# A change to a kernel

A Trainium2 kernel in raw Bass. Each change is traced through the code before it is run; then its result is given, and at the end why.

## The inputs

The reference program's inputs, by name, type and shape:

~~~text
x: float32 [16, 56, 128]
ctx_1024: float32 [16, 1500, 128]
L0_xattn_Wq: float32 [128, 128]
L0_xattn_bq: float32 [128]
L0_xattn_Wk: float32 [128, 128]
L0_xattn_bk: float32 [128]
L0_xattn_Wv: float32 [128, 128]
L0_xattn_bv: float32 [128]
L0_xattn_Wo: float32 [128, 128]
L0_ffn_w_gate: float32 [384, 128]
L0_ffn_w_up: float32 [384, 128]
L0_ffn_w_down: float32 [128, 384]
L1_xattn_Wq: float32 [128, 128]
L1_xattn_Wk: float32 [128, 128]
L1_xattn_Wv: float32 [128, 128]
L1_xattn_gru_wih: float32 [384, 128]
L1_xattn_gru_whh: float32 [384, 128]
L1_xattn_gru_bih: float32 [384]
L1_xattn_gru_bhh: float32 [384]
L1_xattn_slot_norm_w: float32 [128]
L1_xattn_input_norm_w: float32 [128]
L1_ffn_Wg: float32 [8, 128, 512]
L1_ffn_Wu: float32 [8, 128, 512]
L1_ffn_Wd: float32 [8, 512, 128]
~~~

## The kernel

This version passes the check below. Parts that the changes do not touch are left out, as marked.

~~~python
from contextlib import ExitStack
import numpy as np
import concourse.bass as bass
from concourse import mybir
F32 = mybir.dt.float32
F16 = mybir.dt.float16
I32 = mybir.dt.int32
ALU = mybir.AluOpType
ACT = mybir.ActivationFunctionType
AX = mybir.AxisListType
D = 128
BATCH = 16
TOK = 56
T = BATCH * TOK
HALF = T // 2
CTX = 1500
CH = 125
NCH = CTX // CH
HEADS, HD = 16, 8
GROUPS = 4
GH = HEADS // GROUPS
GR = GH * HD
GW = GH * TOK
COLS = HEADS * TOK
MAXT = COLS // 128
KCOLS = 500
NK = CTX // KCOLS
# ... lines 28 to 30 left out
W_SCALE = 8.0
SHIFT_SCALE = 64.0
# ... lines 33 to 50 left out
def wait(engine, semaphore, value):
    if isinstance(value, int) and value <= 0:
        return
    engine.wait_ge(semaphore, value)
# ... lines 55 to 58 left out
def build(nc, dram, out):
    with ExitStack() as ctx:
        def sbuf(name, shape, dt=F32, stack=ctx):
            return stack.enter_context(nc.sbuf_tensor(name, shape, dt))
        def sem(name):
            return ctx.enter_context(nc.semaphore(name))
        ps = ctx.enter_context(nc.psum_tensor("ps", [128, 8, 512], F32))
        MAXB, OUTB, MISC = 4, 6, 7
# ... lines 67 to 70 left out
        ctx_hi = sbuf("ctx_hi", [128, BATCH, CTX], F16)
        ctx_lo = sbuf("ctx_lo", [128, BATCH, CTX], F16)
# ... lines 73 to 76 left out
        sd = sbuf("sd", [128, GW])
        rstd = sbuf("rstd", [128, GW])
        row_sq = sbuf("row_sq", [CH, BATCH, NCH])
        w0T = sbuf("w0T", [128, 9, 128])
        ident32 = sbuf("ident32", [128, 128])
# ... lines 82 to 90 stand in the diff
        wv_hi = sbuf("wv_hi", [128, 128], F16, stack=sa)
        wv_lo = sbuf("wv_lo", [128, 128], F16, stack=sa)
        bq_rep = sbuf("bq_rep", [3 * GR, GROUPS], stack=sa)
        bias_qkv = sbuf("bias_qkv", [128, 3], stack=sa)
        bk_scaled = sbuf("bk_scaled", [128, 1], stack=sa)
        head_mask = sbuf("head_mask", [128, HEADS], stack=sa)
        slot_mask = sbuf("slot_mask", [3 * GR, GH], stack=sa)
# ... lines 98 to 104 stand in the diff
        qdiag = [sbuf(f"qdiag{p}", [128, COLS], F16, stack=sa) for p in range(2)]
        q_rep = sbuf("q_rep", [3 * GR, GROUPS, T], F16, stack=sa)
        q_hi = sbuf("q_hi", [128, T], F16, stack=sa)
        v_aug = [sbuf(f"v_aug{p}", [128, NCH, GROUPS, VAUG], stack=sa) for p in range(2)]
        probs = [sbuf(f"probs{p}", [128, COLS], stack=sa) for p in range(3)]
        out_raw = sbuf("out_raw", [128, BATCH, GW], stack=sa)
        tile_max = sbuf("tile_max", [128, MAXT, NK], stack=sa)
        early = out_raw[:].rearrange("p b w -> p (b w)")
        normed = early[:, 0:T]
# ... lines 114 to 125 stand in the diff
        rms_inv = sbuf("rms_inv", [CH, BATCH, NCH])
        row_scale = sbuf("row_scale", [CH, BATCH, NCH])
# ... lines 128 to 151 left out
        query_hi = sbuf("query_hi", [128, T], F16, stack=sc)
        query_lo = sbuf("query_lo", [128, T], F16, stack=sc)
# ... lines 154 to 162 left out
        first_square = sbuf("first_square", [128, GW], stack=sc)
# ... lines 164 to 178 left out
        silu, hidden = ([ffn32[:, 2 * W1 + HALF * (RING * k + i):][:, 0:HALF] for i in range(RING)] for k in range(2))
        w1_hi, w1_lo = ([ffn16[:, W1 * (3 * k + i):][:, 0:W1] for i in range(3)] for k in range(2))
        hidden_hi, hidden_lo = ([ffn16[:, 6 * W1 + HALF * (RING * k + i):][:, 0:HALF] for i in range(RING)] for k in range(2))
        x_hi, x_lo = (ffn16[:, 6 * W1 + HALF * 2 * RING + T * k:][:, 0:T] for k in range(2))
# ... lines 183 to 189 left out
        magic_ready, constants = sem("magic_ready"), sem("constants")
        ready = sem("ready")
        wk_split = sem("wk_split")
        ln_mean, ln_centred, ln_squared, ln_var, ln_sd, ln_rstd, ln_spread, ln_out = (
            sem("ln_" + n) for n in ("mean", "centred", "squared", "var", "sd", "rstd", "spread", "out"))
        q_ready, q_hi_done, q_lo_done = sem("q_ready"), sem("q_hi_done"), sem("q_lo_done")
        q_built, qdiag_built = sem("q_built"), sem("qdiag_built")
        k_ready, k_hi_done, k_lo_done = sem("k_ready"), sem("k_hi_done"), sem("k_lo_done")
        stack_loaded = [sem(f"stack_loaded{p}") for p in range(2)]
        v_ready, v_done = sem("v_ready"), sem("v_done")
        max_ready, max_done = sem("max_ready"), sem("max_done")
        neg_done, pair_hi_done, pair_done = sem("neg_done"), sem("pair_hi_done"), sem("pair_done")
# ... lines 202 to 220 left out
        c_scores, c_maxed, c_biased, c_exped, c_summed, c_inverted, c_weighted, c_attended = (
            sem("c_" + n) for n in ("scores", "maxed", "biased", "exped", "summed", "inverted", "weighted", "attended"))
# ... lines 223 to 232 left out
        h_ready, silu_done, hidden_done, h_hi_done, h_lo_done, h_used, x4_done = (
# ... lines 234 to 243 stand in the diff
        TENSOR_AT = dict(sums=15, turn=18, gates=19, means=24, spread=30, project=30)
        SCALAR_AT = dict(copy=15, tanh=16, cand=18, hi=26)
        VECTOR_AT = dict(rows=14, hidden=19, slots=20, root=24, normed=27, lo=28)
# ... lines 247 to 249 left out
        def schedule(half, it, slots, unit, stages, unit_last=False):
            for slot in slots:
                if unit is not None and not unit_last:
                    unit(slot)
                for offset, for_queries, work in stages:
# ... lines 255 to 260 left out
                    if pair < 0:
                        pair += PAIRS
                        if isinstance(it, int) and it == 0:
# ... lines 264 to 266 left out
                    if of_half < 0 or (for_queries and isinstance(of_it, int) and of_it == ITERS - 1):
                        continue
                    work((of_half * ITERS + of_it) * PAIRS + pair, (of_half * (ITERS - 1) + of_it) * PAIRS + pair, of_half, pair)
                if unit is not None and unit_last:
                    unit(slot)
        def iterations(engine, unit_of, stages, before_drain=None, unit_last=False):
# ... lines 273 to 278 left out
            if before_drain is not None:
# ... lines 280 to 283 left out
        PICKS = (MAXB, 2)
        PROJ = (MISC, MAXB)
        NORMS = [(xT[:], probs[0][:], probs[1][:], normed)] + 3 * [(xT[:], centred_b, squared_b, stream[:])]
        shift_psum = [ps[:, MAXB + p, :].bitcast(F16) for p in range(2)]
        def landed(b, p, dmas):
# ... lines 289 to 297 stand in the diff
            return t[:].unsqueeze(2).to_broadcast([128, 3 * FFN0 // WBLOCK, WBLOCK])
        def by_batches(engine, first, last, body):
            with engine.Fori(0, (last - first) // 2) as turn:
                b = turn * 2 + first
                body(b, first % 2)
# ... lines 303 to 310 stand in the diff
        later_list = [(slot_w[:], "slot_w"), (wv1[:], "wv1"), (wihT[:], "wihT"), (whhT[:], "whhT"), (norm_w[:], "norm_w"), (gru_b[:], "gru_b")]
        LATER = 16 * len(later_list)
        @block.sync
        def _(sp):
# ... lines 315 to 320 left out
            def stack(b, p):
                wait(sp, k_hi_done, NK * (b + 1))
                wait(sp, k_lo_done, NK * (b + 1))
# ... lines 324 to 330 stand in the diff
            load(0, 0)
            for dst, name in k_list:
                sp.dma_start(dst, dram[name]).then_inc(k_params, 16)
            for dst, name in param_list:
# ... lines 335 to 337 left out
            def turn(b, p):
                load(b + 2, p)
                stack(b, p)
                if isinstance(b, int) and b == 0:
# ... lines 342 to 345 left out
            by_batches(sp, 2, 14, turn)
# ... lines 347 to 371 left out
        def _(pool):
            def split(b, p):
                if not (isinstance(b, int) and b < 2):
                    pool.wait_ge(ctx_loaded[p], landed(b, p, 1))
                    nc.gpsimd.tensor_copy(ctx_hi[:, b, :], ctx32[:]).then_inc(ctx_split_hi, 1)
                pool.wait_ge(ctx_split_hi, b + 1)
                nc.gpsimd.tensor_tensor(ctx_lo[:, b, :], ctx32[:], ctx_hi[:, b, :], ALU.subtract).then_inc(ctx_split, 1)
            def plain_queries(b, p):
                wait(pool, max_ready, UNITS * (b - 1))
                nc.gpsimd.tensor_tensor(
                    qdiag[p][:].rearrange("p (h t) -> p h t", h=HEADS),
                    q_hi[:, bass.ts(b, TOK)].unsqueeze(1).to_broadcast([128, HEADS, TOK]),
                    head_mask[:].unsqueeze(2).to_broadcast([128, HEADS, TOK]), ALU.mult).then_inc(qdiag_built, 1)
            def stacked_queries(b, p):
                wait(pool, scores_ready, NCH * (b - 1))
                rows = 3 * GR
                for g in range(GROUPS):
                    last = nc.gpsimd.tensor_tensor(
                        qstack[p][0:rows, GW * g:GW * (g + 1)].rearrange("p (s t) -> p s t", s=GH),
# ... lines 391 to 426 left out
            by_batches(pool, 2, 14, turn)
# ... lines 428 to 432 left out
            nc.gpsimd.tensor_scalar(last_sig, last_sig, MAGIC_16, None, ALU.subtract).then_inc(pool_step, 1)
# ... lines 434 to 440 left out
            def unit_of(half, it):
                def unit(slot):
# ... lines 443 to 446 left out
                    if isinstance(it, int) and it == 0:
# ... lines 448 to 466 left out
            for u in range(UNITS_F):
# ... lines 468 to 470 left out
                nc.gpsimd.tensor_tensor(hidden_lo[i], hidden[i], hidden_hi[i], ALU.subtract).then_inc(h_lo_done, 1)
        @block.scalar
        def _(act):
# ... lines 474 to 477 left out
            def layernorm_sd(n):
                _, centred, squared, _ = NORMS[n]
                for h in range(2):
                    act.wait_ge(ln_centred, 2 * n + h + 1)
                    nc.scalar.activation(squared[:, bass.ts(h, HALF)], centred[:, bass.ts(h, HALF)], ACT.Square).then_inc(ln_squared, 1)
                act.wait_ge(ln_var, n + 1)
                wait(act, ln_rstd, n)
                nc.scalar.activation(sd[:], ps[:, 2, 0:GW], ACT.Sqrt, bias=eps_ln[:]).then_inc(ln_sd, 1)
            def exp(b, c):
                act.wait_ge(scores_ready, NCH * b + c + 1)
                wait(act, pv_done, NCH * b + c - 2)
                nc.scalar.activation(probs[c % 3][0:CH, :].rearrange("p (k w) -> p k w", k=2),
                                     score_tile(c)[0:CH], ACT.Exp,
# ... lines 491 to 500 stand in the diff
                wait(act, pv_done, NCH * (b - 1))
                src = ps[0:CH, MISC, :].rearrange("p (n r) -> p n r", r=GR)
# ... lines 503 to 514 stand in the diff
                if b == 0:
                    act.wait_ge(ready, 2)
                    layernorm_sd(0)
                    act.wait_ge(constants, 1)
                    k_high(0, 0, 0)
                    k_high(0, 0, 1)
            act.wait_ge(params, PARAMS)
            for i in range(2):
                act.wait_ge(q_ready, i + 1)
                nc.scalar.activation(q_hi[:, bass.ts(i, HALF)], ps[:, i, 0:HALF], ACT.Identity,
                                     bias=bias_qkv[:, 0:1]).then_inc(q_hi_done, 1)
            for i in range(2 * GROUPS):
                act.wait_ge(q_ready, i + 3)
                g, h = i // 2, i % 2
                nc.scalar.activation(q_rep[:, g, bass.ts(h, HALF)], ps[0:3 * GR, (2 + i) % 4, 0:HALF], ACT.Identity,
# ... lines 530 to 550 stand in the diff
            act.wait_ge(merged_ready, 1)
            nc.scalar.activation(to_query[:], ps[:, 6, 0:128], ACT.Copy, scale=norm_w[:, 0:1])
            nc.scalar.activation(to_gates[:], ps[:, 6, 128:512], ACT.Copy, scale=norm_w[:, 1:2]).then_inc(weighted, 1)
            for i in range(2 * F0 * 2):
                act.wait_ge(f_ready, i + 1)
                dst = (gate, up)[i // (2 * F0)]
                nc.scalar.copy(dst[:, i % (2 * F0) // 2, bass.ts(i % 2, HALF)], ps[:, i % 6, 0:HALF]).then_inc(f_copied, 1)
# ... lines 558 to 561 left out
            def rounded_here(n, k, t, done):
                act.wait_ge(scale_done, k + 1)
                nc.scalar.activation(t, t, ACT.Identity, bias=magic[:, 0:1], scale=q_inv[:, k:k + 1]).then_inc(act_step, 1)
                act.wait_ge(act_step, 2 * n + 1)
                nc.scalar.activation(t, t, ACT.Identity, bias=magic[:, 1:2]).then_inc(act_step, 1)
# ... lines 567 to 578 left out
            for h in range(2):
                act.wait_ge(first_ready, h + 1)
                nc.scalar.activation(query_hi[:, bass.ts(h, HALF)], ps[:, 6 + h, 0:HALF], ACT.Copy, scale=norm_w[:, 1:2]).then_inc(first_hi, 1)
# ... lines 582 to 584 left out
            def unit_of(half, it):
                def unit(slot):
                    b, k = divmod(slot, SLOTS)
                    n = (half * ITERS + it) * UNITS_C + b
                    if k == 0:
                        act.wait_ge(c_biased, n + 1)
                        if not (isinstance(n, int) and n < 4):
# ... lines 592 to 623 left out
            def silu_of(u):
                act.wait_ge(h_ready, u + 1)
                wait(act, hidden_done, u - RING + 1)
                nc.scalar.activation(silu[u % RING], ps[:, 2 * (u % 2), 0:HALF], ACT.Silu, scale=1.0 / W1_SCALE).then_inc(silu_done, 1)
# ... lines 628 to 637 left out
        def _(dve):
            def layernorm(n, after_squares=None, after_roots=None):
                src, centred, _, dst = NORMS[n]
                for h in range(2):
                    at = bass.ts(h, HALF)
                    dve.wait_ge(ln_mean, 2 * n + h + 1)
                    nc.vector.tensor_tensor(centred[:, at], src[:, at], ps[:, h, 0:HALF], ALU.subtract).then_inc(ln_centred, 1)
                if after_squares:
                    after_squares()
                dve.wait_ge(ln_sd, n + 1)
                nc.vector.reciprocal(rstd[:], sd[:]).then_inc(ln_rstd, 1)
                if after_roots:
                    after_roots()
                for h in range(2):
# ... lines 652 to 661 stand in the diff
                    dve.wait_ge(max_ready, UNITS * b + u + 1)
                    if u == 0:
                        wait(dve, neg_done, b)
                    nc.vector.reduce_max(tile_max[:, u % MAXT, u // MAXT:u // MAXT + 1], ps[:, MAXB + (u + p) % 2, 0:KCOLS],
                                         AX.X).then_inc(max_done, 1)
# ... lines 667 to 678 stand in the diff
                nc.vector.tensor_copy(qstack[p][3 * GR:STACK_ROWS, :], shift_psum[p][3 * GR:STACK_ROWS, 0:COLS]).then_inc(shift_done, 1)
# ... lines 680 to 692 stand in the diff
            nc.vector.memset(magic[:, 1:2], -MAGIC).then_inc(magic_ready, 1)
            nc.vector.memset(ps[:, OUTB, :], 0.0).then_inc(ready, 1)
# ... lines 695 to 697 left out
            def step(instruction, semaphore, value):
                instruction.then_inc(semaphore, 1)
# ... lines 700 to 713 stand in the diff
            step(nc.vector.tensor_scalar(w0_scale[:], w0_scale[:], 1.0 / 7.0, 1e-12, ALU.mult, ALU.max), w0_step, 2)
            nc.vector.reciprocal(w0_inv[:], w0_scale[:]).then_inc(w0_step, 1)
            for i in range(2 * GROUPS):
                g, h = i // 2, i % 2
                dve.wait_ge(q_hi_done, i + 3)
                rows = slice(2 * GR, 3 * GR)
# ... lines 720 to 739 stand in the diff
                dve.wait_ge(ctx_split, BATCH)
                dve.wait_ge(row_sq_done, BATCH)
                nc.vector.reciprocal(a, ps[:, PICKS[h] + 1, 0:HALF]).then_inc(rden_done, 1)
                dve.wait_ge(rden_done, h + 1)
                nc.vector.tensor_tensor(b, ps[:, PICKS[h], 0:HALF], a, ALU.mult).then_inc(attn_done, 1)
                dve.wait_ge(attn_done, h + 1)
                nc.vector.tensor_scalar(a, b, bias_qkv[:, 2:3], None, ALU.add).then_inc(attn_bias_done, 1)
            normalise(0)
            evacuate_output(15)
            for h in range(2):
# ... lines 750 to 752 left out
                nc.vector.tensor_tensor(xT[:, bass.ts(h, HALF)], xT[:, bass.ts(h, HALF)], ps[:, PROJ[h], 0:HALF], ALU.add).then_inc(x1_done, 1)
# ... lines 754 to 759 left out
            layernorm(1, row_norms)
# ... lines 761 to 765 left out
            def scale_of(k, parts):
                if parts > 1:
                    chain(nc.vector.reduce_max(amax[:, k:k + 1], amax_part[:, k, 0:parts], AX.X))
                nc.vector.tensor_scalar(amax_diag[:], ident32[:], (amax if parts > 1 else amax_part[:, :, 0])[:, k:k + 1], None, ALU.mult).then_inc(amax_diag_done, 1)
                dve.wait_ge(amax_spread, k + 1)
                chain(nc.vector.reduce_max(amax_all[:, k:k + 1], ps[:, 7, 0:128], AX.X))
# ... lines 772 to 774 left out
            def rounded(k, t, done, value):
                chain(nc.vector.tensor_scalar(t, t, q_inv[:, k:k + 1], MAGIC, ALU.mult, ALU.add))
                nc.vector.tensor_scalar(t, t, MAGIC, q_scale[:, k:k + 1], ALU.subtract, ALU.mult).then_inc(done, 1)
                dve.wait_ge(done, value)
            def part_max(k, i, t):
                chain(nc.vector.tensor_reduce(amax_part[:, k, i:i + 1], t, AX.X, ALU.max, apply_absolute_value=True))
            def copied_maxima(k, t):
                for i in range(2 * F0):
                    dve.wait_ge(f_copied, (k - 1) * 2 * F0 + i + 1)
                    part_max(k, i, t[:, i // 2, bass.ts(i % 2, HALF)])
# ... lines 785 to 795 left out
            for f in range(F0 - 1):
                dve.wait_ge(sig_done, f + 1)
                chain(nc.vector.tensor_scalar(sig[:, f, :], sig[:, f, :], MAGIC_16, MAGIC_16 + TOP_16, ALU.add, ALU.min))
                chain(nc.vector.scalar_tensor_tensor(out=gate[:, f, :], in0=sig[:, f, :], scalar=MAGIC_16, in1=gate[:, f, :], op0=ALU.subtract, op1=ALU.mult))
# ... lines 800 to 813 left out
            for h in range(2):
                dve.wait_ge(down_ready, h + 1)
                nc.vector.tensor_tensor(xT[:, bass.ts(h, HALF)], xT[:, bass.ts(h, HALF)], ps[:, h, 0:HALF], ALU.add).then_inc(x2_done, 1)
            dve.wait_ge(x2_done, 2)
            def first_mean_squares():
                dve.wait_ge(ln_rstd, 3)
                nc.vector.tensor_tensor(first_square[:], ps[:, 2, 0:GW], rstd[:], ALU.mult).then_inc(first_sq, 1)
                dve.wait_ge(first_sq, 1)
                nc.vector.tensor_tensor(first_square[:], first_square[:], rstd[:], ALU.mult).then_inc(first_sq, 1)
            layernorm(2, None, first_mean_squares)
# ... lines 824 to 830 left out
            nc.vector.tensor_tensor(halves_of(squared_b), halves_of(centred_b), ps[:, 4:6, 0:HALF], ALU.mult).then_inc(first_slots, 1)
            for h in range(2):
                dve.wait_ge(first_hi, h + 1)
                nc.vector.scalar_tensor_tensor(out=query_lo[:, bass.ts(h, HALF)], in0=ps[:, 6 + h, 0:HALF], scalar=norm_w[:, 1:2],
                                               in1=query_hi[:, bass.ts(h, HALF)], op0=ALU.mult, op1=ALU.subtract).then_inc(first_done, 1)
            dve.wait_ge(rms_inv_done, 2)
            def logits_shift(half, it, b):
# ... lines 838 to 842 left out
                nc.vector.tensor_reduce(c_max[i][:].rearrange("p (k c) -> p k c", k=2), wide, AX.X, ALU.max).then_inc(c_maxed, 1)
# ... lines 844 to 847 left out
            def weights(n, half, b):
# ... lines 849 to 851 left out
                nc.vector.reduce_sum(c_sum[i][:], c_prob[b % 4][:], AX.X).then_inc(c_summed, 1)
# ... lines 853 to 889 left out
            def new_slots(m, k, half, pair):
                slots = slots_of(half, pair)
                dve.wait_ge(cand_done, m + 1)
                step(nc.vector.tensor_tensor(t[:, 4, :], slots, t[:, 3, :], ALU.subtract), g_step, 4 * m + 3)
# ... lines 894 to 910 left out
            def query_low(m, k, half, pair):
                at = bass.ts(half * PAIRS + pair, PT)
                dve.wait_ge(qc_hi, k + 1)
                nc.vector.scalar_tensor_tensor(out=query_lo[:, at], in0=ps[:, QUERY, 256:256 + PT], scalar=norm_w[:, 1:2], in1=query_hi[:, at],
                                               op0=ALU.mult, op1=ALU.subtract).then_inc(qc_done, 1)
            iterations(dve, unit_of, [
                (VECTOR_AT["rows"], False, update_rows), (VECTOR_AT["hidden"], False, hidden_part), (VECTOR_AT["slots"], False, new_slots),
                (VECTOR_AT["slots"], True, slot_squares), (VECTOR_AT["root"], True, root_guess), (VECTOR_AT["normed"], True, normed_slots),
# ... lines 919 to 923 left out
            def weights_low(e):
                dve.wait_ge(w1_hi_done, e + 1)
                nc.vector.scalar_tensor_tensor(out=w1_lo[e % 3], in0=w1_f32[e % 2], scalar=W1_SCALE, in1=w1_hi[e % 3],
                                               op0=ALU.mult, op1=ALU.subtract).then_inc(w1_lo_done, 1)
# ... lines 928 to 930 left out
            layernorm(3, lambda: weights_high(0), lambda: weights_low(0))
# ... lines 932 to 934 left out
            nc.vector.tensor_tensor(x_lo, stream[:], x_hi, ALU.subtract).then_inc(x_lo_done, 1)
            for u in range(UNITS_F):
# ... lines 937 to 939 left out
                nc.vector.scalar_tensor_tensor(out=hidden[i], in0=silu[i], scalar=1.0 / W1_SCALE, in1=ps[:, 2 * (u % 2) + 1, 0:HALF],
# ... lines 941 to 946 left out
            for h in range(2):
                dve.wait_ge(h_used, UNITS_F)
                nc.vector.scalar_tensor_tensor(out=xT[:, bass.ts(h, HALF)], in0=ps[:, 4 + h, 0:HALF], scalar=1.0 / W1_SCALE,
                                               in1=xT[:, bass.ts(h, HALF)], op0=ALU.mult, op1=ALU.add).then_inc(x4_done, 1)
        @block.tensor
        def _(pe):
            def layernorm(n, after_variance=None):
                src, _, squared, _ = NORMS[n]
                for i in range(2):
                    nc.tensor.matmul(ps[:, i, 0:HALF], ones_mean[:], src[:, bass.ts(i, HALF)], start=True, stop=True).then_inc(ln_mean, 1)
                pe.wait_ge(ln_squared, 2 * (n + 1))
                for i in range(4):
                    last = nc.tensor.matmul(ps[32 * i:32 * i + 32, 2, 0:GW], ones_mean[:, 0:32], squared[:, bass.ts(i, GW)], start=True, stop=True)
                last.then_inc(ln_var, 1)
                if after_variance:
                    after_variance()
                pe.wait_ge(ln_rstd, n + 1)
                for i in range(4):
                    last = nc.tensor.matmul(ps[:, 3 + i // 2, bass.ts(i % 2, GW)], spread[:, i, :], rstd[:], start=True, stop=True)
                    if i % 2:
                        last.then_inc(ln_spread, 1)
            def keys(b, j):
                if j == 0:
                    wait(pe, ctx_split, b + 1)
                    wait(pe, v_done, NV * b)
                else:
                    pe.wait_ge(k_lo_done, NK * b + j)
                rhs_hi, rhs_lo = (t[:, b, bass.ts(j, KCOLS)] for t in (ctx_hi, ctx_lo))
                for i, (w, r) in enumerate(((wk_hi, rhs_hi), (wk_lo, rhs_hi), (wk_hi, rhs_lo))):
                    last = nc.tensor.matmul(ps[:, MISC, 0:KCOLS], w[:], r, start=(i == 0), stop=(i == 2))
                last.then_inc(k_ready, 1)
            def values(b, f):
                if f == 0:
                    pe.wait_ge(k_lo_done, NK * (b + 1))
                else:
                    pe.wait_ge(v_done, NV * b + f)
                for i in range(VCH):
                    l_hi, l_lo = (t[:, b, bass.ts(VCH * f + i, CH)] for t in (ctx_hi, ctx_lo))
                    for k, (l, w) in enumerate(((l_hi, wv_hi), (l_hi, wv_lo), (l_lo, wv_hi))):
                        last = nc.tensor.matmul(ps[0:CH, MISC, bass.ts(i, D)], l, w[:], start=(k == 0), stop=(k == 2))
                last.then_inc(v_ready, 1)
            def maxima(b, p, units):
                for u in units:
                    t, j = u % MAXT, u // MAXT
                    wait(pe, max_done, UNITS * b + u - 1)
                    if u == 0:
                        wait(pe, qdiag_built, b + 1)
                    if u == 1:
                        wait(pe, shift_done, b)
# ... lines 996 to 1020 stand in the diff
                    pe.wait_ge(q_built, b + 1)
                    pe.wait_ge(shift_done, b + 1)
                wait(pe, exp_done, NCH * b + c - 1)
                for g in range(GROUPS):
                    last = nc.tensor.matmul(ps[0:CH, 2 * (c % 2) + g // 2, bass.ts(g % 2, GW)],
                                            kstack[p][0:STACK_ROWS, g, bass.ts(c, CH)],
                                            qstack[p][0:STACK_ROWS, bass.ts(g, GW)], start=True, stop=True)
                last.then_inc(scores_ready, 1)
            def weigh(b, p, c):
                if c == 0:
                    wait(pe, out_done, b)
                    pe.wait_ge(v_done, NV * (b + 1))
                pe.wait_ge(exp_done, NCH * b + c + 1)
                three = (GH - 1) * TOK
                for g in range(GROUPS):
                    nc.tensor.matmul(ps[GR * g:GR * g + (GH - 1) * HD + 1, OUTB, 0:three], v_aug[p][0:CH, c, g, HD:],
                                     probs[c % 3][0:CH, GW * g:GW * g + three], start=(c == 0), stop=(c == NCH - 1),
                                     skip_group_check=True)
                for g in range(GROUPS):
                    last = nc.tensor.matmul(ps[GR * g:GR * g + HD + 1, OUTB, three:GW], v_aug[p][0:CH, c, g, 0:HD + 1],
                                            probs[c % 3][0:CH, GW * g + three:GW * (g + 1)], start=False,
                                            stop=(c == NCH - 1), skip_group_check=True)
                last.then_inc(pv_done, 1)
            def first_keys():
                pe.wait_ge(constants, 1)
                keys(0, 0)
            pe.wait_ge(first_params, 16 * len(first_list))
            layernorm(0, first_keys)
            keys(0, 1)
# ... lines 1050 to 1056 stand in the diff
                if i == 2:
                    pe.wait_ge(q_hi_done, 2)
                nc.tensor.matmul(ps[0:3 * GR, (2 + i) % 4, 0:HALF], wq_rep[:, g, :], normed[:, bass.ts(h, HALF)],
                                 start=True, stop=True).then_inc(q_ready, 1)
                if i == 1:
# ... lines 1062 to 1068 stand in the diff
                    for i in range(9):
                        last = nc.tensor.transpose(ps[:, i // 3, bass.ts(i % 3, 128)], w0[:, i // 3, bass.ts(i % 3, 128)], ident32[:])
# ... lines 1071 to 1084 stand in the diff
                                        start=(s == 0), stop=(s == GH - 1))
                if s == GH - 1:
                    last.then_inc(picked, 1)
# ... lines 1088 to 1102 stand in the diff
                for s in range(GH):
                    pick_rows(1, k, s)
# ... lines 1105 to 1107 left out
            layernorm(1)
# ... lines 1109 to 1119 left out
            for i in range(4 * F0):
# ... lines 1121 to 1124 left out
                nc.tensor.matmul(ps[:, i % 6, 0:HALF], w0T[:, 3 * m + i % (2 * F0) // 2, :], stream[:, bass.ts(i % 2, HALF)],
# ... lines 1126 to 1131 left out
            for h in range(2):
                for f in range(F0):
                    last = nc.tensor.matmul(ps[:, h, 0:HALF], w0T[:, 6 + f, :], gate[:, f, bass.ts(h, HALF)], start=(f == 0), stop=(f == F0 - 1))
                last.then_inc(down_ready, 1)
            pe.wait_ge(x2_done, 2)
            layernorm(2)
            pe.wait_ge(ln_out, 6)
            pe.wait_ge(first_inv, 2)
            for i in range(4):
                last = nc.tensor.matmul(ps[:, 4 + i // 2, bass.ts(i % 2, GW)], spread[:, i, :], first_square[:], start=True, stop=True)
# ... lines 1142 to 1144 left out
            for h in range(2):
                nc.tensor.matmul(ps[:, 6 + h, 0:HALF], to_query[:], squared_b[:, bass.ts(h, HALF)], start=True, stop=True).then_inc(first_ready, 1)
            pe.wait_ge(first_done, 1)
            def unit_of(half, it):
                def unit(slot):
                    b, k = divmod(slot, SLOTS)
                    n = (half * ITERS + it) * UNITS_C + b
                    if isinstance(n, int) and n == 1 and k == 0:
                        pe.wait_ge(first_done, 2)
                        pe.wait_ge(merged, 2)
                    if k == 0:
                        wait(pe, c_exped, n - 1)
                        if b % 2 == 0 and not (isinstance(it, int) and it == 0):
# ... lines 1158 to 1210 left out
            layernorm(3)
            def product(bank, w, w_at, x_high, x_low, first, last):
# ... lines 1213 to 1216 left out
            def hidden_of(u):
# ... lines 1218 to 1223 left out
                product(ps[:, 2 * h + 1, 0:HALF], e % 3, FFN1 + 128 * f, x_hi[:, at], x_lo[:, at], True, True).then_inc(h_ready, 1)
# ... lines 1225 to 1293 left out
~~~

## The check

Each version is built for the chip and then run in the instruction-level simulator with its race detector on. The run must end, and the outputs must be finite and agree with the reference within bounds. A version can fail by a data race, a semaphore race, a deadlock, NaN or inf, wrong values, a read of memory that it has not written, or a refusal by the build. The simulator fills memory that was never written with NaN and refuses most reads of bytes that still belong to an earlier tile.

## Change 1, to the kernel above

~~~diff
--- before.py
+++ after.py
@@ -82,9 +82,6 @@
         sa = ExitStack()
         w0_scale = sbuf("w0_scale", [128, 3 * FFN0 // WBLOCK], stack=sa)
         w0_inv = sbuf("w0_inv", [128, 3 * FFN0 // WBLOCK], stack=sa)
-        wqT = sbuf("wqT", [128, 128], stack=sa)
-        wkT = sbuf("wkT", [128, 128], stack=sa)
-        wvT = sbuf("wvT", [128, 128], stack=sa)
         woT = sbuf("woT", [128, 128], stack=sa)
         wk_hi = sbuf("wk_hi", [128, 128], F16, stack=sa)
         wk_lo = sbuf("wk_lo", [128, 128], F16, stack=sa)
@@ -98,7 +95,7 @@
         ident = sbuf("ident", [128, 128], F16, stack=sa)
         ctx32 = sbuf("ctx32", [128, CTX], stack=sa)
         rows_in = sbuf("rows_in", [128, NCH * D], stack=sa)
-        k_hi = sbuf("k_hi", [128, CTX], F16, stack=sa)
+        k_hi = [sbuf(f"k_hi{p}", [128, CTX], F16, stack=sa) for p in range(2)]
         k_lo = sbuf("k_lo", [128, CTX], F16, stack=sa)
         kstack = [sbuf(f"kstack{p}", [128, GROUPS, CTX], F16, stack=sa) for p in range(2)]
         qstack = [sbuf(f"qstack{p}", [128, COLS], F16, stack=sa) for p in range(2)]
@@ -114,12 +111,13 @@
         w0 = early[:, T:T + 3 * FFN0].rearrange("p (m i) -> p m i", m=3)
         w0_blocks = early[:, T:T + 3 * FFN0].rearrange("p (k i) -> p k i", i=WBLOCK)
         wq_rep = early[:, 2048:2048 + 3 * 128].rearrange("p (g r) -> p g r", g=GROUPS)
+        wqT, wkT, wvT = (early[:, 2432 + 128 * i:2432 + 128 * (i + 1)] for i in range(3))
         attended = [t[:, 0:T] for t in (ctx32, rows_in)]
         rows_sq = rows_in[0:CH].rearrange("p (c d) -> p c d", c=NCH)
         free_stack = kstack[0][:].rearrange("p g c -> p (g c)").bitcast(F32)
         pick = free_stack[:, 0:512].rearrange("p (s f) -> p s f", s=GH)
         pick_sum = free_stack[:, 512:1024].rearrange("p (s f) -> p s f", s=GH)
-        neg_max = sbuf("neg_max", [128, MAXT], stack=sa)
+        neg_max = ps[:, OUTB, GW:GW + MAXT]
         neg_pair = sbuf("neg_pair", [128, MAXT, 2], F16, stack=sa)
         sa.close()
         ctx_rows = sbuf("ctx_rows", [CH, BATCH // 2, NCH, D + 1])
@@ -234,10 +232,14 @@
             sem(n) for n in ("h_ready", "silu_done", "hidden_done", "h_hi_done", "h_lo_done", "h_used", "x4_done"))
         w1_hi_done, w1_lo_done, x_hi_done, x_lo_done = (sem(n) for n in ("w1_hi_done", "w1_lo_done", "x_hi_done", "x_lo_done"))
         UNITS = MAXT * NK
-        PER_STEP = [1, 2, 2, 2, 1, 2, 3, 2, 2, 2, 2, 0]
-        assert sum(PER_STEP) == UNITS and len(PER_STEP) == NCH
-        FIRST_UNIT = [sum(PER_STEP[:c]) for c in range(NCH + 1)]
-        JOBS = {1: ("k", 1), 4: ("k", 2), 7: ("v", 0), 9: ("v", 1), 11: ("v", 2)}
+        FIRST_STEPS = [2, 2, 2, 2, 2, 2, 2, 2, 2, 2, 1, 0]
+        FIRST_VALUES = {7: 0, 9: 1, 11: 2}
+        PER_STEP = [2, 2, 2, 2, 2, 2, 2, 2, 1, 1, 1, 2]
+        AHEAD = 10
+        UNITS_AHEAD = sum(PER_STEP[AHEAD:])
+        assert sum(PER_STEP) == UNITS == sum(FIRST_STEPS) and len(PER_STEP) == NCH
+        KEYS_AT = {9: (2, 0), 11: (2, 1), 1: (1, 2)}
+        VALUES_AT = {3: 0, 5: 1, 7: 2}
         FOLDS = 7
         STACK_DMAS = 3 * GROUPS
         UPD, TURN, GATES, QUERY = 4, 5, 6, 7
@@ -289,9 +291,16 @@
             return 8 * dmas * b + (16 if p == 0 else 8) * dmas
         def halves_of(t):
             return t.rearrange("p (k w) -> p k w", k=2)
-        def halves(c):
-            units = list(range(FIRST_UNIT[c], FIRST_UNIT[c + 1]))
+        def step_units(steps, c):
+            if steps is PER_STEP and c < AHEAD:
+                first = UNITS_AHEAD + sum(PER_STEP[:c])
+            else:
+                first = sum(steps[0 if steps is not PER_STEP else AHEAD:c])
+            return list(range(first, first + steps[c]))
+        def halves(units):
             return units[:(len(units) + 1) // 2], units[(len(units) + 1) // 2:]
+        def others(b, p, steps):
+            return (b + steps, p if steps == 2 else 1 - p)
         def score_tile(c):
             return ps[:, 2 * (c % 2):2 * (c % 2) + 2, 0:2 * GW]
         def blocks(t):
@@ -303,8 +312,8 @@
                 body(b + 1, (first + 1) % 2)
         block = ctx.enter_context(nc.Block())
         first_list = [(xT[:], "xT"), (ones_mean[:], "ones_mean"), (spread[:], "spread")]
-        k_list = [(wkT[:], "wkT"), (wvT[:], "wvT"), (bias_qkv[:], "bias_qkv")]
-        param_list = [(wqT[:], "wqT"), (head_mask[:], "head_mask"), (wq_rep, "wq_rep"), (bq_rep[:], "bq_rep"),
+        k_list = [(wkT, "wkT"), (wvT, "wvT"), (bias_qkv[:], "bias_qkv")]
+        param_list = [(wqT, "wqT"), (head_mask[:], "head_mask"), (wq_rep, "wq_rep"), (bq_rep[:], "bq_rep"),
                       (slot_mask[:], "slot_mask"), (ident32[:], "ident"), (w0, "w0"), (ones[:], "ones"), (woT[:], "woT")]
         param_list += [(t[3 * GR:STACK_ROWS].rearrange("p g c -> p (g c)"), "shift_rows") for t in kstack]
         PARAMS = 16 * len(param_list)
@@ -324,7 +333,7 @@
                 wait(sp, scores_ready, NCH * (b - 1))
                 for g in range(GROUPS):
                     rows = slice(GR * g, GR * (g + 1))
-                    for r, src in ((0, k_hi), (1, k_lo), (2, k_hi)):
+                    for r, src in ((0, k_hi[p]), (1, k_lo), (2, k_hi[p])):
                         sp.dma_start(kstack[p][GR * r:GR * (r + 1), g, :], src[rows, :]).then_inc(stack_loaded[p], 16)
             for dst, name in first_list:
                 sp.dma_start(dst, dram[name]).then_inc(first_params, 16)
@@ -491,10 +500,10 @@
                                      scale=float(HD) ** -0.5 / W_SCALE).then_inc(exp_done, 1)
             def k_high(b, p, j):
                 act.wait_ge(k_ready, NK * b + j + 1)
-                wait(act, max_ready, UNITS * b)
-                if not (isinstance(b, int) and b == 0):
-                    wait(act, stack_loaded[1 - p], landed(b - 1, 1 - p, STACK_DMAS))
-                nc.scalar.activation(k_hi[:, bass.ts(j, KCOLS)], ps[:, MISC, 0:KCOLS], ACT.Identity,
+                if not (isinstance(b, int) and b < 2):
+                    wait(act, max_ready, UNITS * (b - 1))
+                    wait(act, stack_loaded[p], landed(b - 2, p, STACK_DMAS))
+                nc.scalar.activation(k_hi[p][:, bass.ts(j, KCOLS)], ps[:, MISC, 0:KCOLS], ACT.Identity,
                                      bias=bk_scaled[:]).then_inc(k_hi_done, 1)
             def v_evacuate(b, p, f):
                 act.wait_ge(v_ready, NV * b + f + 1)
@@ -503,12 +512,6 @@
                 dst = v_aug[p][0:CH, VCH * f:VCH * (f + 1)].rearrange("p c g r -> p (c g) r")
                 nc.scalar.activation(dst[:, :, HD + 1:], src[:, :, 0:GR - HD], ACT.Copy, scale=1.0 / W_SCALE)
                 nc.scalar.activation(dst[:, :, 0:HD], src[:, :, GR - HD:], ACT.Copy, scale=1.0 / W_SCALE).then_inc(v_done, 1)
-            def prepare(b, p, c, keys=True):
-                kind, i = JOBS.get(c, (None, 0))
-                if kind == "k" and keys:
-                    k_high(b, p, i)
-                if kind == "v":
-                    v_evacuate(b, p, i)
             for b in range(2):
                 act.wait_ge(ctx_loaded[b], 16)
                 nc.scalar.copy(ctx_hi[:, b, :], ctx32[:]).then_inc(ctx_split_hi, 1)
@@ -530,21 +533,28 @@
                                      bias=bq_rep[:, g:g + 1]).then_inc(q_hi_done, 1)
             k_high(0, 0, 2)
             for c in range(NCH):
-                prepare(0, 0, c, False)
+                if c in FIRST_VALUES:
+                    v_evacuate(0, 0, FIRST_VALUES[c])
                 if c == NCH - 1:
                     load_table(ACT.Exp)
                 if c == 8:
                     act.wait_ge(w0_turned, 3)
                     nc.scalar.copy(w0T[:].rearrange("p (k m) i -> p k (m i)", k=3), ps[:, 0:3, 0:3 * 128]).then_inc(w0_done, 1)
-            def main(b, p):
-                k_high(b + 1, 1 - p, 0)
+            k_high(1, 1, 0)
+            k_high(1, 1, 1)
+            def main(b, p, batches=2):
                 for c in range(NCH):
                     exp(b, c)
-                    prepare(b + 1, 1 - p, c)
+                    if c in KEYS_AT and KEYS_AT[c][0] <= batches:
+                        later, j = KEYS_AT[c]
+                        k_high(*others(b, p, later), j)
+                    if c in VALUES_AT and batches:
+                        v_evacuate(b + 1, 1 - p, VALUES_AT[c])
             main(0, 0)
-            by_batches(act, 1, 15, main)
-            for c in range(NCH):
-                exp(15, c)
+            main(1, 1)
+            by_batches(act, 2, 14, main)
+            main(14, 0, 1)
+            main(15, 1, 0)
             act.wait_ge(row_sq_done, BATCH)
             nc.scalar.activation(row_sq[:], row_sq[:], ACT.Sqrt, bias=eps_rms[0:CH, :], scale=1.0 / D).then_inc(rms_done, 1)
             layernorm_sd(1)
@@ -652,10 +662,12 @@
                     at = bass.ts(h, HALF)
                     dve.wait_ge(ln_spread, 2 * n + h + 1)
                     nc.vector.tensor_tensor(dst[:, at], centred[:, at], ps[:, 3 + h, 0:HALF], ALU.mult).then_inc(ln_out, 1)
-            def k_low(b, j):
+            def k_low(b, p, j):
                 dve.wait_ge(k_hi_done, NK * b + j + 1)
+                if j == 0 and not (isinstance(b, int) and b == 0):
+                    dve.wait_ge(stack_loaded[1 - p], landed(b - 1, 1 - p, STACK_DMAS))
                 nc.vector.scalar_tensor_tensor(out=k_lo[:, bass.ts(j, KCOLS)], in0=ps[:, MISC, 0:KCOLS],
-                                               scalar=bk_scaled[:], in1=k_hi[:, bass.ts(j, KCOLS)],
+                                               scalar=bk_scaled[:], in1=k_hi[p][:, bass.ts(j, KCOLS)],
                                                op0=ALU.add, op1=ALU.subtract).then_inc(k_lo_done, 1)
             def maxima(b, p, units):
                 for u in units:
@@ -667,12 +679,12 @@
             def shift_halves(b):
                 dve.wait_ge(max_done, UNITS * (b + 1))
                 wait(dve, pair_done, b)
-                nc.vector.tensor_reduce(neg_max[:], tile_max[:], AX.X, ALU.max, negate=True).then_inc(neg_done, 1)
+                nc.vector.tensor_reduce(neg_max, tile_max[:], AX.X, ALU.max, negate=True).then_inc(neg_done, 1)
                 dve.wait_ge(neg_done, b + 1)
                 wait(dve, shift_ready, b)
-                nc.vector.tensor_scalar(neg_pair[:, :, 0], neg_max[:], 1.0 / SHIFT_SCALE, None, ALU.mult).then_inc(pair_hi_done, 1)
+                nc.vector.tensor_scalar(neg_pair[:, :, 0], neg_max, 1.0 / SHIFT_SCALE, None, ALU.mult).then_inc(pair_hi_done, 1)
                 dve.wait_ge(pair_hi_done, b + 1)
-                nc.vector.scalar_tensor_tensor(out=neg_pair[:, :, 1], in0=neg_max[:], scalar=1.0 / SHIFT_SCALE,
+                nc.vector.scalar_tensor_tensor(out=neg_pair[:, :, 1], in0=neg_max, scalar=1.0 / SHIFT_SCALE,
                                                in1=neg_pair[:, :, 0], op0=ALU.mult, op1=ALU.subtract).then_inc(pair_done, 1)
             def shift_rows(b, p):
                 dve.wait_ge(shift_ready, b + 1)
@@ -680,13 +692,6 @@
             def evacuate_output(b):
                 wait(dve, pv_done, NCH * (b + 1))
                 nc.vector.tensor_copy(out_raw[:, b, :], ps[:, OUTB, 0:GW]).then_inc(out_done, 1)
-            def prepare(b, p, c, keys=True):
-                maxima(b, p, range(FIRST_UNIT[c], FIRST_UNIT[c + 1]))
-                kind, i = JOBS.get(c, (None, 0))
-                if kind == "k" and keys:
-                    k_low(b, i)
-                if c == NCH - 2:
-                    shift_halves(b)
             nc.vector.memset(eps_ln[:], LN_EPS).then_inc(ready, 1)
             nc.vector.memset(eps_rms[:], RMS_EPS).then_inc(ready, 1)
             nc.vector.memset(magic[:, 0:1], MAGIC)
@@ -700,14 +705,14 @@
                 dve.wait_ge(semaphore, value)
             def split_weights():
                 dve.wait_ge(k_params, 16 * len(k_list))
-                nc.vector.tensor_scalar(wk_hi[:], wkT[:], W_SCALE, None, ALU.mult).then_inc(wk_split, 1)
-                nc.vector.tensor_scalar(wv_hi[:], wvT[:], W_SCALE, None, ALU.mult).then_inc(wk_split, 1)
+                nc.vector.tensor_scalar(wk_hi[:], wkT, W_SCALE, None, ALU.mult).then_inc(wk_split, 1)
+                nc.vector.tensor_scalar(wv_hi[:], wvT, W_SCALE, None, ALU.mult).then_inc(wk_split, 1)
                 nc.vector.tensor_scalar(bk_scaled[:], bias_qkv[:, 1:2], W_SCALE, None, ALU.mult)
                 dve.wait_ge(wk_split, 2)
-                nc.vector.scalar_tensor_tensor(out=wk_lo[:], in0=wkT[:], scalar=W_SCALE, in1=wk_hi[:], op0=ALU.mult, op1=ALU.subtract)
-                nc.vector.scalar_tensor_tensor(out=wv_lo[:], in0=wvT[:], scalar=W_SCALE, in1=wv_hi[:], op0=ALU.mult, op1=ALU.subtract).then_inc(constants, 1)
-            layernorm(0, split_weights, lambda: k_low(0, 0))
-            k_low(0, 1)
+                nc.vector.scalar_tensor_tensor(out=wk_lo[:], in0=wkT, scalar=W_SCALE, in1=wk_hi[:], op0=ALU.mult, op1=ALU.subtract)
+                nc.vector.scalar_tensor_tensor(out=wv_lo[:], in0=wvT, scalar=W_SCALE, in1=wv_hi[:], op0=ALU.mult, op1=ALU.subtract).then_inc(constants, 1)
+            layernorm(0, split_weights, lambda: k_low(0, 0, 0))
+            k_low(0, 0, 1)
             dve.wait_ge(params, PARAMS)
             nc.vector.tensor_copy(ident[:], ident32[:]).then_inc(ready, 1)
             step(nc.vector.tensor_reduce(w0_scale[:], w0_blocks, AX.X, ALU.max, apply_absolute_value=True), w0_step, 1)
@@ -720,20 +725,38 @@
                 dst = q_rep[rows, g, bass.ts(h, HALF)]
                 nc.vector.scalar_tensor_tensor(out=dst, in0=ps[rows, (2 + i) % 4, 0:HALF], scalar=bq_rep[rows, g:g + 1],
                                                in1=dst, op0=ALU.add, op1=ALU.subtract).then_inc(q_lo_done, 1)
-            k_low(0, 2)
+            k_low(0, 0, 2)
             dve.wait_ge(w0_divided, 1)
             nc.vector.tensor_scalar(w0, w0, MAGIC, MAGIC, ALU.add, ALU.subtract).then_inc(w0_step, 1)
             for c in range(NCH):
-                prepare(0, 0, c, False)
+                maxima(0, 0, step_units(FIRST_STEPS, c))
+                if c == NCH - 2:
+                    shift_halves(0)
             shift_rows(0, 0)
-            def main(b, p):
-                k_low(b + 1, 0)
+            k_low(1, 1, 0)
+            maxima(1, 1, range(1))
+            k_low(1, 1, 1)
+            maxima(1, 1, range(1, UNITS_AHEAD))
+            def main(b, p, batches=2):
                 for c in range(NCH):
-                    prepare(b + 1, 1 - p, c)
-                shift_rows(b + 1, 1 - p)
-                evacuate_output(b)
+                    later = 1 if c < AHEAD else 2
+                    if c == AHEAD and batches:
+                        shift_rows(b + 1, 1 - p)
+                        if batches == 2:
+                            k_low(*others(b, p, 2), 0)
+                    if later <= batches:
+                        maxima(*others(b, p, later), step_units(PER_STEP, c))
+                    if c == 0 and not (isinstance(b, int) and b == 0):
+                        evacuate_output(b - 1)
+                    if c == AHEAD - 1 and batches:
+                        shift_halves(b + 1)
+                    if c in KEYS_AT and KEYS_AT[c][1] and KEYS_AT[c][0] <= batches:
+                        k_low(*others(b, p, KEYS_AT[c][0]), KEYS_AT[c][1])
             main(0, 0)
-            by_batches(dve, 1, 15, main)
+            main(1, 1)
+            by_batches(dve, 2, 14, main)
+            main(14, 0, 1)
+            main(15, 1, 0)
             def normalise(h):
                 dve.wait_ge(picked, 2 * (h + 1))
                 a, b = attended[h][:, 0:HALF], attended[h][:, HALF:T]
@@ -996,25 +1019,12 @@
                     if t == 0:
                         wait(pe, k_hi_done, NK * b + j + 1)
                     nc.tensor.matmul(ps[:, MAXB + (u + p) % 2, 0:KCOLS], qdiag[p][:, bass.ts(t, 128)],
-                                     k_hi[:, bass.ts(j, KCOLS)], start=True, stop=True).then_inc(max_ready, 1)
+                                     k_hi[p][:, bass.ts(j, KCOLS)], start=True, stop=True).then_inc(max_ready, 1)
             def shift(b, p):
                 pe.wait_ge(pair_done, b + 1)
                 for t in range(MAXT):
                     last = nc.tensor.transpose(shift_psum[p][3 * GR:STACK_ROWS, bass.ts(t, 128)], neg_pair[:, t, :], ident[:])
                 last.then_inc(shift_ready, 1)
-            def prepare(b, p, c, weigh_last=None, k_jobs=True):
-                first, second = halves(c)
-                maxima(b, p, first)
-                kind, i = JOBS.get(c, (None, 0))
-                if kind == "k" and k_jobs:
-                    keys(b, i)
-                if kind == "v":
-                    values(b, i)
-                if weigh_last:
-                    weigh(*weigh_last)
-                maxima(b, p, second)
-                if c == NCH - 1:
-                    shift(b, p)
             def scores(b, p, c):
                 if c == 0:
                     pe.wait_ge(stack_loaded[p], landed(b, p, STACK_DMAS))
@@ -1050,7 +1060,7 @@
             pe.wait_ge(ln_out, 2)
             pe.wait_ge(params, PARAMS)
             for i in range(2):
-                nc.tensor.matmul(ps[:, i, 0:HALF], wqT[:], normed[:, bass.ts(i, HALF)], start=True, stop=True).then_inc(q_ready, 1)
+                nc.tensor.matmul(ps[:, i, 0:HALF], wqT, normed[:, bass.ts(i, HALF)], start=True, stop=True).then_inc(q_ready, 1)
             for i in range(2 * GROUPS):
                 g, h = i // 2, i % 2
                 wait(pe, q_lo_done, i - 3)
@@ -1062,7 +1072,13 @@
                     keys(0, 2)
             pe.wait_ge(ready, 6)
             for c in range(NCH):
-                prepare(0, 0, c, None, False)
+                first, second = halves(step_units(FIRST_STEPS, c))
+                maxima(0, 0, first)
+                if c in FIRST_VALUES:
+                    values(0, FIRST_VALUES[c])
+                maxima(0, 0, second)
+                if c == NCH - 1:
+                    shift(0, 0)
                 if c == 8:
                     pe.wait_ge(q_lo_done, 2 * GROUPS)
                     pe.wait_ge(w0_rounded, 1)
@@ -1071,14 +1087,33 @@
                         if i % 3 == 2:
                             last.then_inc(w0_turned, 1)
             pe.wait_ge(w0_done, 1)
-            def main(b, p):
-                keys(b + 1, 0)
+            keys(1, 0)
+            maxima(1, 1, range(1))
+            keys(1, 1)
+            maxima(1, 1, range(1, UNITS_AHEAD))
+            def main(b, p, batches=2, also=None):
                 for c in range(NCH):
                     scores(b, p, c)
-                    prepare(b + 1, 1 - p, c, (b, p, c - 1) if c else None)
-                weigh(b, p, NCH - 1)
+                    if c == AHEAD and batches:
+                        shift(b + 1, 1 - p)
+                    later = 1 if c < AHEAD else 2
+                    first, second = halves(step_units(PER_STEP, c) if later <= batches else [])
+                    maxima(*others(b, p, later), first)
+                    if c in KEYS_AT and KEYS_AT[c][0] <= batches:
+                        keys(b + KEYS_AT[c][0], KEYS_AT[c][1])
+                    if c in VALUES_AT and batches:
+                        values(b + 1, VALUES_AT[c])
+                    if c:
+                        weigh(b, p, c - 1)
+                    elif not (isinstance(b, int) and b == 0):
+                        weigh(b - 1, 1 - p, NCH - 1)
+                    maxima(*others(b, p, later), second)
+                    if also:
+                        also(c)
             main(0, 0)
-            by_batches(pe, 1, 15, main)
+            main(1, 1)
+            by_batches(pe, 2, 14, main)
+            main(14, 0, 1)
             def pick_rows(h, k, s):
                 last = nc.tensor.matmul(ps[:, PICKS[h] + k, 0:HALF], (pick, pick_sum)[k][:, s, :],
                                         out_raw[:, BATCH // 2 * h:BATCH // 2 * (h + 1), bass.ts(s, TOK)],
@@ -1088,15 +1123,13 @@
             def project_output(h):
                 pe.wait_ge(attn_bias_done, h + 1)
                 nc.tensor.matmul(ps[:, PROJ[h], 0:HALF], woT[:], attended[h][:, 0:HALF], start=True, stop=True).then_inc(proj_ready, 1)
-            for c in range(NCH):
-                scores(15, 1, c)
-                if c:
-                    weigh(15, 1, c - 1)
+            def first_picks(c):
                 if c == 3:
                     pe.wait_ge(picks_loaded, 32)
                     pe.wait_ge(out_done, BATCH - 1)
                 if 3 <= c < 3 + 2 * GH:
                     pick_rows(0, 1 - (c - 3) // GH, (c - 3) % GH)
+            main(15, 1, 0, first_picks)
             weigh(15, 1, NCH - 1)
             pe.wait_ge(out_done, BATCH)
             for k in (1, 0):
~~~

### Trace

1. Hunks in order.
- wqT, wkT and wvT lose their own SBUF and become views of `early` at columns 2432 to 2816.
- `k_hi` becomes two buffers.
- `neg_max` moves from SBUF to `ps[:, OUTB, GW:GW + MAXT]`, which is bank 6, columns 224 to 231.
- The schedule constants become FIRST_STEPS, PER_STEP, AHEAD=10, KEYS_AT and VALUES_AT. The helpers `step_units` and `others` are new.
- SP stack DMAs read `k_hi[p]`.
- ACT: `k_high` waits are relaxed to b-1 and b-2, and main issues keys for b+2.
- DVE: `k_low` gains a stack_loaded wait; shift_halves, shift_rows and evacuate_output move.
- PE: keys, values, maxima, shift and the last weigh move. Batches 14 and 15 use flags.

2. Sizes. GW = 4*56 = 224, MAXT = 7, NK = 3, UNITS = 21. PER_STEP sums to 16+1+1+1+2 = 21 and FIRST_STEPS sums to 20+1 = 21. UNITS_AHEAD = 1+2 = 3. For batch b+1, c=0 runs units 3,4; c=5 runs 13,14; c=7 runs 17,18; c=8 runs 19; c=9 runs 20. For batch b+2, c=10 runs unit 0 and c=11 runs units 1,2. Every unit is covered once.

3. Do the weight views collide? w0T has 9 blocks of 128, so w0 spans 896 to 2048, wq_rep spans 2048 to 2432, and the new views end at 2816 of 3584. Batch 10 of out_raw is the first to overwrite column 2432. DVE writes it after `wait(dve, pv_done, ...)`, and that PE completion follows the query matmuls in PE order. wkT and wvT are read by DVE in split_weights, whose results PE used many batches before. The views are loaded by the same DMAs, and `k_params` and `params` are waited for. Closed.

4. SBUF grows by 3000 bytes for the second k_hi and shrinks by 1536 and the small neg_max. The total cannot be formed because allocations are left out.

5. Can `k_hi[p]` be overwritten early? k_high(b) waits `UNITS * (b - 1)` of max_ready, which is all maxima of b-2, and `landed(b - 2, p, STACK_DMAS)`. For b=2 that is 192 = 12 DMAs of 16. The increments of stack(2) need k_hi_done 9, so they cannot satisfy that wait. k_low(b-2) read the same buffer, and keys waits on k_lo_done before the next k_ready. `k_lo` stays single, and `dve.wait_ge(stack_loaded[1 - p], landed(b - 1, 1 - p, STACK_DMAS))` guards it at j=0. The writes at j=1,2 follow in the DVE queue behind that wait.

6. Do the keys deadlock? At main(b), c=9, keys(b+2,0) needs v_done NV*(b+2); VALUES_AT finishes batch b+1 at c=7. k_high(b+2,0) is at ACT c=9. DVE does k_low(b+2,0) at c=10 after shift_rows. It needs stack(b+1) landed, which needs scores_ready NCH*b, already reached. PE keys(b+2,1) at c=11 needs that k_low. DVE does k_low(b+2,1) at c=11, and PE keys(b+2,2) comes in the next main at c=1. values at c=3 needs k_lo_done NK*(b+2), given at c=1. No cycle in the printed lines.

7. Pool feeds qdiag_built b+3 at c=10. plain_queries(b+2) waits max_ready UNITS*(b+1), which is met. The Pool turn body is left out, so its order relative to stacked_queries(b+2) cannot be read.

8. Does the delayed weigh block anything? weigh(b-1,11) is at PE c=0. exp(b,2) waits pv_done NCH*b, which it supplies. v_evacuate(b+1) at c=3 waits the same value. evacuate_output(b-1) follows DVE's c=0 maxima, whose second unit PE issues after the weigh. weigh(b,0) at PE c=1 waits out_done b. All progress.

9. MAX banks. Unit 0 of b+2 uses bank 4+p and waits max_done UNITS*(b+2)-1, so unit 19 of b+1 has been read. Unit 1 uses the bank of shift(b+1,1-p) and waits shift_done b+2, given at DVE c=10. tile_max is guarded by the neg_done wait at u=0. Ordered.

10. Tails. main(14,0,1) skips b+2, and shift_rows(15) runs at c=10. main(15,1,0) evacuates 14 at c=0, and first_picks waits out_done 15 at c=3. scores(15,0) waits shift_done 16, so the bank 5 read is done before the picks write banks 4 and 5. No dangling wait.

11. Is `neg_max` legal in PSUM? It is fp32, DVE writes and reads it, and each reader has one PSUM tensor operand because neg_pair is SBUF. evacuate_output reads only columns 0:224. weigh writes columns 0:224 of bank 6, so bytes are disjoint. The start=True of weigh(b,p,0) clears bits, not data. Legal as an operand.

12. Who else is in bank 6 at that time? DVE main(b), c=9, reads unit 20 and then runs shift_halves(b+1): a write to bank 6 and two reads. PE at c=9 issues scores(b,9), maxima unit 20, keys(b+2,0) and `weigh(b, p, c - 1)`, which is weigh(b,p,8) writing `ps[GR * g:..., OUTB, ...]` across all four quadrants. Its waits are exp_done NCH*b+9 and, only at c=0, out_done and v_done. Nothing there names neg_done or pair_done.

13. Does something order them indirectly? DVE waits max_done 21*(b+2), which follows unit 20's matmul, issued before weigh(8); it says nothing of weigh(8). `wait(dve, shift_ready, b)` concerns the previous shift. keys(b+2,0) waits ctx_split and v_done only. The first later ordering is `pe.wait_ge(pair_done, b + 1)` in shift at c=10, after weigh(8). For b=0, weigh(0,0,8) and the neg_max accesses of batch 1 are unordered, and this repeats each batch through main(14).

14. Can they overlap in time? DVE still has a 500-column reduce (about 0.5 µs) after unit 20 before the tensor_reduce. PE has three 500-column key matmuls and then eight fp32 matmuls. The windows fall close together. The Trainium skill's PSUM page says a TensorE write and a VectorE read or write in one bank and quadrant collide even at disjoint columns, and that the guard must be by bank. Previously neg_max was in SBUF, so shift_halves never entered bank 6.

15. Weighing. Schedules, k_hi buffering and aliases hold in the printed lines. The one fault is bank 6 shared by unordered PE weigh writes and DVE neg_max accesses, first met in main(0,0) at c=9. The bytes are disjoint, so a detector that compares bytes alone would let it by; that is the main doubt, with the unseen space total second. The forecast is a data race of the bank-conflict kind.

Verdict before the run: it fails with a data race (chance of passing: 40 in 100).

### Result

The version failed with a data race.

~~~text
PsumBankConflict: PSUM bank conflict (core 0): DVE WRITE(ps) and the earlier PE WRITE(ps) both use PSUM bank 6, partitions 0-31, and nothing orders them: the earlier instruction is PE instruction #280 and engine DVE is only synchronized with PE instructions through #272.
Prior Instruction I-6128 :  PE Matmult out=[dt.float32@ps_set+3240:[[4096, 9], [1, 56]]] in=[dt.float32@probs2_set+168:[[896, 125], [1, 56]], dt.float32@v_aug0_set+1056:[[1584, 125], [1, 9]]] start_tensor_calc=False stop_tensor_calc=False tile_size=(128, 32) tile_position=(0, 0) 
Current Instruction I-3384 : DVE TensorReduce wait:S[pair_done]>=1 out=[dt.float32@ps_set+3296:[[4096, 128], [1, 7]]] in=[dt.float32@tile_max_set:[[21, 128], [3, 7], [1, 3]]] op=AluOpType.max axis=AxisListType.X negate=True  update:S[neg_done]++1
~~~

## Trying a fix

Steps 12 and 13 found this. DVE's TensorReduce I-3384 is the `neg_max` write of `shift_halves(1)`; PE matmul I-6128 belongs to the weigh of chunk 8 (`probs2`, `v_aug0`), number 280, while DVE knows PE only through 272. Here `neg_max` leaves bank 6, and batch 15's idle `out_raw` slot supplies SBUF without allocation.

~~~diff
--- before.py
+++ after.py
@@ -118,5 +118,5 @@
         pick = free_stack[:, 0:512].rearrange("p (s f) -> p s f", s=GH)
         pick_sum = free_stack[:, 512:1024].rearrange("p (s f) -> p s f", s=GH)
-        neg_max = ps[:, OUTB, GW:GW + MAXT]
+        neg_max = out_raw[:, BATCH - 1, 0:MAXT]
         neg_pair = sbuf("neg_pair", [128, MAXT, 2], F16, stack=sa)
         sa.close()
~~~

All `neg_max` accesses leave PSUM, so `shift_halves` no longer meets the weigh matmuls in bank 6. The new view starts at column 3360 of `early`, past the weight views' end at 2816. `evacuate_output(15)` writes that slot only after the last `shift_halves`, ordered through `pair_done` and `shift_ready`. The space total is unchanged. The remaining risk is a fault in left-out Pool or SP lines around the new key schedule, hidden so far; passing looks likely. Chance of passing: 84 in 100.

The patched version passed the check.

The pass confirms that no unordered bank 6 access remains and that the hidden Pool and SP lines raise no fault; the patched version was not run on a chip. The patch cures the fault by taking `neg_max` out of PSUM. It adds no wait and no allocation, and keeps the second `k_hi` and the new schedule. It gives up only the PSUM placement of this scratch.

## Why change 1 failed

The deciding rule is on the PSUM page of the Trainium skill: guard PSUM by bank and quadrant, disjoint columns included. Before the change `neg_max` had its own SBUF tensor, so `shift_halves` needed no order against `weigh`. A chip would likely be harmed when the accesses overlap (not run): `PSUM_COLLISION` and mostly dropped VectorE writes.

The trace in hindsight. Steps 12 and 13 decided it, and they hold: `weigh(b, p, c - 1)` at c = 9 writes bank 6, and nothing there names neg_done or pair_done.

The result settles both doubts of step 15: the checker goes by bank and partitions, not by bytes alone, and the build found space. Step 4 could not form the total, and step 7 rested on the left-out Pool turn; the patched version, with those lines unchanged, shows no fault there. Step 14's closeness in time was an estimate, and no run tested it.

To carry over. When a small scratch moves from SBUF into free columns of a PSUM bank, list every instruction of another engine on that bank and quadrant and find the semaphore ordering each one against the scratch accesses; free columns do not separate them.
